# A change to a kernel

A Trainium2 kernel in Tile for eight cores. Each change is traced through the code before it is run; then its result is given, and at the end why.

## The inputs

From the reference program:

~~~python
kernel_name = 'mk_conv_preact_d2_conv_nchw128_3c73a5'
~~~

The reference program's inputs, by name, type and shape, before any split over the cores:

~~~text
x: bfloat16 [8, 128, 256, 256]
L0_conv_theta_s: bfloat16 [128, 2]
L0_conv_w_dw: bfloat16 [128]
L0_conv_w_pw: bfloat16 [128, 128]
L1_conv_w_c1: bfloat16 [128, 512]
L1_conv_b_c1: bfloat16 [128]
L1_conv_bn1_g: bfloat16 [128]
L1_conv_bn1_b: bfloat16 [128]
L1_conv_dw_w: bfloat16 [128, 1, 3, 3]
L1_conv_dw_b: bfloat16 [128]
L1_conv_gn_g: bfloat16 [128]
L1_conv_gn_b: bfloat16 [128]
L1_conv_pw1_w: bfloat16 [128, 128]
L1_conv_pw1_b: bfloat16 [128]
L1_conv_pw2_w: bfloat16 [128, 128]
L1_conv_pw2_b: bfloat16 [128]
L1_conv_w_c2: bfloat16 [512, 128]
L1_conv_b_c2: bfloat16 [512]
L1_conv_bn2_g: bfloat16 [512]
L1_conv_bn2_b: bfloat16 [512]
~~~

## The kernel

This version passes the check below. Parts that the changes do not touch are left out, as marked.

~~~python
import numpy as np
import concourse.bass as bass
from concourse import mybir
from concourse.libnrt import (
    PhysicalAddress,
    get_dma_mask_from_physical,
    logical_to_physical_core_id,
)
f32 = mybir.dt.float32
bf = mybir.dt.bfloat16
A = mybir.ActivationFunctionType
ALU = mybir.AluOpType
ET = mybir.EngineType
PSUM = bass.MemoryType.PSUM
GROUPS = [list(range(8))]
NBLK = 32
ORD = {ET.PE, ET.Activation, ET.DVE, ET.Pool}
HW = 65536
CH = 8192
def input_shard_spec():
    return {"x": (("core_a", "core_b", "hbm"), None, None, None)}
def _consts():
# ... lines 23 to 28 left out
    for g in range(4):
        for m in range(128):
            o = 32 * g + m % 32
            selg[o - o % 4 : o - o % 4 + 4, g, m] = 0.25
    e32 = (c[:, None] % 32 == np.arange(32)[None, :]).astype(np.float32)
    g4 = (c[:, None] // 4 == c[None, :] // 4).astype(np.float32) / 4.0
    return sel.reshape(128, 512), selg.reshape(128, 512), e32, g4, np.eye(128, dtype=np.float32)
def kernel(tc, ins, outs):
    nc = tc.nc
    V, S, T, PL = nc.vector, nc.scalar, nc.tensor, nc.gpsimd
    out = outs[0]
    xin = ins["x"][:, :, :, :].rearrange("n c h w -> (n c) h w")
    sel_np, selg_np, e32_np, g4_np, id_np = _consts()
    def cload(tile, arr, name):
        t = nc.inline_tensor(np.ascontiguousarray(arr, dtype=np.float32), name=name)
        nc.gpsimd.dma_start(tile, t[:, :])
    with tc.tile_pool(name="const", bufs=1) as cp, tc.tile_pool(name="big", bufs=1) as bp:
        B = bp.tile([128, NBLK, 2048], bf, name="B")
        ident = cp.tile([128, 128], bf, name="ident")
        ph = cp.tile([128, 128], bf, name="ph")
        mh = cp.tile([128, 128], bf, name="mh")
        g4 = cp.tile([128, 128], bf, name="g4")
        ones = cp.tile([128, 128], f32, name="ones")
        pw2T = cp.tile([128, 128], bf, name="pw2T")
        c2f = cp.tile([128, 4, 128], f32, name="c2f")
        c2b = cp.tile([128, 4, 128], bf, name="c2b")
        wc2 = cp.tile([128, 4, 128], bf, name="wc2")
        Wg1 = cp.tile([128, 4, 128], bf, name="Wg1")
        W1s = cp.tile([128, 4, 128], bf, name="W1s")
        D2 = cp.tile([128, 9, 32], bf, name="D2")
        vec = cp.tile([128, 160], f32, name="vec")
        vused = [0]
        def nv(n=1):
            a = vused[0]
            vused[0] += n
            assert vused[0] <= 160
            return vec[:, a : a + n]
        def rstd_of(var, eps):
            r = nv()
            V.tensor_scalar(r, var, eps, None, op0=ALU.add)
            PL.tensor_tensor(r, r, mhalf[:, 0:1], op=ALU.pow)
            return r
        mhalf = nv(5)
        V.memset(mhalf, -0.5)
        dbq = nv(4)
        A12 = nv(2)
        A3 = nv()
        bn1g, bn1b = nv(), nv()
        bn2g, bn2b = nv(4), nv(4)
        with tc.tile_pool(name="early", bufs=1) as ep, tc.tile_pool(name="stream", bufs=3) as sp, tc.tile_pool(
            name="psA", bufs=2, space=PSUM
        ) as pp:
            def pspair():
                return pp.tile([128, 2, 512], f32, name="ppair", tag="ppair", bufs=4)
            def two():
                a, b = pspair(), pspair()
                return (a, b), (lambda i: (a, b)[i // 2][:, i % 2, :])
            selg = ep.tile([128, 4, 128], bf, name="selg")
            Wq0 = ep.tile([128, 4, 128], bf, name="Wq0")
            selb = ep.tile([128, 4, 128], bf, name="selb")
            e32 = ep.tile([128, 32], bf, name="e32")
            D = ep.tile([128, 2, 2, 32], bf, name="D")
            DL = ep.tile([128, 2, 32], bf, name="DL")
            DR = ep.tile([128, 2, 32], bf, name="DR")
            cb = ep.tile([128, 1], mybir.dt.int32, name="cb")
            idf = ep.tile([128, 16], f32, name="idf")
            idx = ep.tile([128, 16], mybir.dt.int32, name="idx")
            ms = ep.tile([128, 4], f32, name="ms")
            wt = ep.tile([128, 4], f32, name="wt")
            W0wd = ep.tile([128, 128], bf, name="W0wd")
            Wp = ep.tile([128, 4, 128], f32, name="Wp")
            W0s = ep.tile([128, 128], bf, name="W0s")
            Wq = ep.tile([128, 4, 128], bf, name="Wq")
            stx = ep.tile([128, 128, 6], f32, name="stx")
            raw = ep.tile([128, 128 * 8], bf, name="raw")
            svec = ep.tile([128, 64], bf, name="svec")
            sv = ep.tile([128, 64], f32, name="sv")
            with tc.manual_schedule(engines=ORD):
                th = svec[:, 0:2]
                nc.sync.dma_start(th, ins["L0_conv_theta_s"][:, :])
                FL = ep.tile([128, 514], bf, name="FL")
                xch = ins["x"][:, :, :, :].rearrange("n c h w -> (n c) (h w)")
                def ends_load(f):
                    V.memset(FL[:, 257 * f : 257 * f + 257], 0.0)
                    nc.sync.dma_start(FL[:, 257 - 257 * f : 514 - 257 * f], xch[:, (HW - 257) * f : (HW - 257) * f + 257])
                ends_load(0)
                PL.iota(cb[:], pattern=[[0, 1]], base=0, channel_multiplier=HW)
                cload(e32[:], e32_np, "ce32")
                cload(ident[:], id_np, "cid")
                V.tensor_scalar(ms[:, 0:2], th, 0.0, None, op0=ALU.is_gt)
                V.tensor_scalar(ms[:, 2:4], ms[:, 0:2], -1.0, 1.0, op0=ALU.mult, op1=ALU.add)
# ... lines 120 to 123 left out
                V.scalar_tensor_tensor(base, my, -256.0, own, op0=ALU.mult, op1=ALU.add)
                V.tensor_tensor(base, base, mx, op=ALU.subtract)
                V.tensor_scalar(idf[:, 0:1], base, 257.0, None, op0=ALU.add)
                for k in range(1, 8):
                    V.tensor_scalar(idf[:, k : k + 1], base, float(k * CH), None, op0=ALU.add)
                V.tensor_scalar(idf[:, 8:9], base, 257.0 + CH // 2, None, op0=ALU.add)
                V.tensor_copy(idx[:, 0:9], idf[:, 0:9])
                V.tensor_tensor(wt[:, 2:4], ms[:, 0:2], th, op=ALU.subtract)
                V.tensor_scalar(wt[:, 0:2], wt[:, 2:4], -1.0, 1.0, op0=ALU.mult, op1=ALU.add)
                for dy in range(2):
                    for dx in range(2):
                        V.tensor_scalar(
                            D[:, dy, dx, :], e32[:], wt[:, 2 * dy : 2 * dy + 1], wt[:, 2 * dx + 1 : 2 * dx + 2],
                            op0=ALU.mult, op1=ALU.mult,
                        )
                    V.tensor_scalar(DL[:, dy, :], D[:, dy, 0, :], ms[:, 3:4], None, op0=ALU.mult)
                    V.tensor_scalar(DR[:, dy, :], D[:, dy, 1, :], ms[:, 1:2], None, op0=ALU.mult)
                case = ep.tile([128, 4], f32, name="case")
                for i in range(4):
                    a_, b_ = ms[:, 2 - 2 * (i // 2) : 3 - 2 * (i // 2)], ms[:, 3 - 2 * (i % 2) : 4 - 2 * (i % 2)]
                    V.tensor_tensor(case[:, i : i + 1], a_, b_, op=ALU.mult)
                def ends(dst, f):
                    for i in range(4):
                        o = 257 - 256 * (i // 2) - i % 2
                        sl, cs = FL[:, o : o + 257], case[:, i : i + 1]
                        if i == 0:
                            V.tensor_scalar(dst, sl, cs, None, op0=ALU.mult)
                        else:
                            V.scalar_tensor_tensor(dst, sl, cs, dst, op0=ALU.mult, op1=ALU.add)
                xflat = ins["x"][:, :, :, :].rearrange("n c h w -> (n c h w)").rearrange("(e u) -> e u", u=1)
                def gather(dst, i):
                    PL.indirect_dma_start(
                        dst,
                        None,
                        xflat,
                        bass.IndirectOffsetOnAxis(ap=idx[:, i : i + 1], axis=0),
                        oob_is_err=False,
                    )
                chunks = []
                def load_chunk(k):
                    xc = sp.tile([128, 8456], bf, name="xc", tag="xc")
                    if k == 0:
                        gather(xc[:, 257 : 257 + CH // 2], 0)
                        gather(xc[:, 257 + CH // 2 : CH + 257], 8)
                        ends(xc[:, 0:257], 0)
                    elif k == 7:
                        gather(xc[:, 0:CH], 7)
                        ends(xc[:, CH : CH + 257], 1)
                        V.memset(xc[:, CH + 257 : CH + 258], 0.0)
                    else:
                        gather(xc[:, 0 : CH + 257], k)
                    return xc
                OH = ep.tile([128, 8, 64], bf, name="OH")
                chunks.append(load_chunk(0))
                chunks.append(load_chunk(1))
                def vload(col, name, n=1):
                    src = ins[name]
                    if n == 1:
                        nc.scalar.dma_start(svec[:, col : col + 1], src[:].rearrange("(c u) -> c u", u=1))
                    else:
                        nc.scalar.dma_start(svec[:, col : col + n], src[:].rearrange("(b c) -> c b", c=128))
                names = [
                    ("L0_conv_w_dw", 1),
                    ("L1_conv_dw_b", 1),
                    ("L1_conv_gn_g", 1),
                    ("L1_conv_gn_b", 1),
                    ("L1_conv_pw1_b", 1),
                    ("L1_conv_bn1_g", 1),
                    ("L1_conv_bn1_b", 1),
                    ("L1_conv_bn2_g", 4),
                    ("L1_conv_bn2_b", 4),
                ]
                col, vc = 2, {}
                for nm, n in names:
                    vc[nm] = (col, n)
                    vload(col, nm, n)
                    col += n
                dwc = col
                nc.scalar.dma_start(
                    svec[:, dwc : dwc + 9], ins["L1_conv_dw_w"][:, :, :, :].rearrange("c u a b -> c (u a b)")
                )
                ncol = dwc + 9
                cload(OH[:].rearrange("p a b -> p (a b)"), np.repeat(np.eye(128, 8), 64, axis=1), "coh")
                cload(ph[:], id_np * 0.5, "cph")
                cload(mh[:], id_np * -0.5, "cmh")
                cload(selb[:].rearrange("p a b -> p (a b)"), sel_np, "csel")
                cload(selg[:].rearrange("p a b -> p (a b)"), selg_np, "cselg")
                cload(g4[:], g4_np, "cg4")
                rw = lambda i, n=1: raw[:, 128 * i : 128 * (i + n)]
                nc.scalar.dma_start(rw(0), ins["L0_conv_w_pw"][:, :])
                nc.scalar.dma_start(rw(1, 4), ins["L1_conv_w_c1"][:, :])
                nc.scalar.dma_start(rw(5), ins["L1_conv_pw1_w"][:, :])
                nc.scalar.dma_start(rw(6), ins["L1_conv_pw2_w"][:, :])
                nc.scalar.dma_start(wc2[:], ins["L1_conv_w_c2"][:, :].rearrange("(b p) c -> p b c", p=128))
                V.tensor_copy(sv[:, 0:2], svec[:, 0:2])
                V.tensor_copy(sv[:, 2:ncol], svec[:, 2:ncol])
                V.memset(ones[:], 1.0 / 512.0)
                def vv(nm):
                    c0, n = vc[nm]
                    return sv[:, c0 : c0 + n]
                wyx = ep.tile([128, 2, 3], f32, name="wyx")
                tmp6 = ep.tile([128, 2, 3], f32, name="tmp6")
                for k in range(3):
                    V.tensor_scalar(wyx[:, :, k], sv[:, 0:2], -1.0, float(-(k - 1)), op0=ALU.mult, op1=ALU.add)
                V.tensor_scalar(tmp6[:], wyx[:], -1.0, None, op0=ALU.mult)
                V.tensor_tensor(wyx[:], wyx[:], tmp6[:], op=ALU.max)
                V.tensor_scalar(wyx[:], wyx[:], -1.0, 1.0, op0=ALU.mult, op1=ALU.add)
                V.tensor_scalar(wyx[:], wyx[:], 0.0, None, op0=ALU.max)
                tap = ep.tile([128, 9], f32, name="tap")
                for ky in range(3):
                    V.tensor_scalar(tap[:, 3 * ky : 3 * ky + 3], wyx[:, 1, :], wyx[:, 0, ky : ky + 1], None, op0=ALU.mult)
                pt = pspair()
                T.matmul(pt[:, 0, 0:128], rw(0), ident[:], start=True, stop=True)
                for i in range(4):
                    T.matmul(pt[:, 1, 128 * i : 128 * i + 128], rw(1 + i), ident[:], start=True, stop=True)
                T.matmul(pt[:, 0, 128:256], rw(5), ident[:], start=True, stop=True)
                T.matmul(pt[:, 0, 256:384], rw(6), ident[:], start=True, stop=True)
                V.tensor_scalar(W0wd[:], pt[:, 0, 0:128], vv("L0_conv_w_dw"), None, op0=ALU.mult)
                V.tensor_copy(pw2T[:], pt[:, 0, 256:384])
                band = ep.tile([128, 4, 128], f32, name="band")
                V.tensor_copy(band[:].rearrange("p a b -> p (a b)"), pt[:, 1, :])
                hs = ep.tile([128, 4, 128], f32, name="hs")
                for i, (u, w, o) in enumerate(
                    [(0, 1, ALU.add), (2, 3, ALU.add), (0, 1, ALU.subtract), (2, 3, ALU.subtract)]
                ):
                    V.tensor_tensor(hs[:, i, :], band[:, u, :], band[:, w, :], op=o)
                V.tensor_tensor(Wp[:, 0, :], hs[:, 0, :], hs[:, 1, :], op=ALU.add)
                V.tensor_tensor(Wp[:, 1, :], hs[:, 0, :], hs[:, 1, :], op=ALU.subtract)
                V.tensor_tensor(Wp[:, 2, :], hs[:, 2, :], hs[:, 3, :], op=ALU.add)
                V.tensor_tensor(Wp[:, 3, :], hs[:, 2, :], hs[:, 3, :], op=ALU.subtract)
                V.tensor_scalar(Wp[:], Wp[:], 0.5, None, op0=ALU.mult)
                pw1T = ep.tile([128, 128], f32, name="pw1T")
                V.tensor_copy(pw1T[:], pt[:, 0, 128:256])
                w1r = ep.tile([128, 128], bf, name="w1r")
                V.tensor_scalar(w1r[:], pw1T[:], vv("L1_conv_gn_g"), None, op0=ALU.mult)
                w1rf = ep.tile([128, 128], f32, name="w1rf")
                V.tensor_copy(w1rf[:], w1r[:])
                rhs2 = ep.tile([128, 2], f32, name="rhs2")
                V.tensor_copy(rhs2[:, 0:1], vv("L1_conv_dw_b"))
                V.memset(rhs2[:, 1:2], 1.0)
                p2, p3 = pspair(), pspair()
                for g in range(4):
                    T.matmul(p2[:, 0, 128 * g : 128 * g + 128], selb[:, g, :], w1r[:], start=True, stop=True)
                T.matmul(p2[:, 1, 0:2], w1rf[:], rhs2[:], start=True, stop=True)
                T.matmul(p2[:, 1, 2:3], pw1T[:], vv("L1_conv_gn_b"), start=True, stop=True)
                for g in range(4):
                    T.matmul(p3[:, 0, g : g + 1], selb[:, g, :], svec[:, vc["L1_conv_dw_b"][0] : vc["L1_conv_dw_b"][0] + 1], start=True, stop=True)
                V.tensor_copy(Wg1[:].rearrange("p a b -> p (a b)"), p2[:, 0, :])
                V.tensor_copy(A12, p2[:, 1, 0:2])
                V.tensor_scalar(A3, p2[:, 1, 2:3], vv("L1_conv_pw1_b"), None, op0=ALU.add)
                V.tensor_copy(dbq, p3[:, 0, 0:4])
                V.tensor_copy(bn1g, vv("L1_conv_bn1_g"))
                V.tensor_copy(bn1b, vv("L1_conv_bn1_b"))
                V.tensor_copy(bn2g, vv("L1_conv_bn2_g"))
                V.tensor_copy(bn2b, vv("L1_conv_bn2_b"))
                for t9 in range(9):
                    V.tensor_scalar(D2[:, t9, :], e32[:], sv[:, dwc + t9 : dwc + t9 + 1], None, op0=ALU.mult)
                pw0 = pspair()
                for g in range(4):
                    T.matmul(pw0[:, 0, 128 * g : 128 * g + 128], selb[:, g, :], W0wd[:], start=True, stop=True)
                V.tensor_copy(Wq0[:].rearrange("p a b -> p (a b)"), pw0[:, 0, :])
                wed = ep.tile([128, 8], f32, name="wed")
                for i, (ax, k) in enumerate([(0, 0), (0, 2), (1, 0), (1, 2)]):
                    V.tensor_copy(wed[:, i : i + 1], wyx[:, ax, k : k + 1])
                for i, (ky, kx) in enumerate([(0, 0), (0, 2), (2, 0), (2, 2)]):
                    V.tensor_scalar(wed[:, 4 + i : 5 + i], tap[:, 3 * ky + kx : 3 * ky + kx + 1], -1.0, None, op0=ALU.mult)
                EO = ep.tile([128, 128], bf, name="EO")
                V.memset(EO[:], 0.0)
                ACT_STAT = (5, 13, 21)
                as1 = ep.tile([128, 3], f32, name="as1")
                as2 = ep.tile([128, 3], f32, name="as2")
                n1 = 0
                for k in range(8):
                    xc = chunks[k]
                    if k == 7:
                        tst = ep.tile([128, 6], f32, name="tst")
                        V.bn_stats(tst[:], xc[:, CH : CH + 258])
                        pre = nv(2)
# ... lines 302 to 308 left out
                    for j in range(4):
                        b = 4 * k + j
                        pss, pq = two()
                        for n4 in range(4):
                            for g in range(4):
                                for q in range(4):
# ... lines 315 to 321 left out
                                    if c0:
                                        parts.append((DL[:, dy, :], 0, 1))
                                    if c1 < 64:
                                        parts.append((DR[:, dy, :], 63, 64))
                                    for i_, (W_, e0, e1) in enumerate(parts):
                                        T.matmul(
                                            pv[:, :, e0:e1],
# ... lines 329 to 335 left out
                        if b not in ACT_STAT:
                            for r in range(4):
                                V.bn_stats(stx[:, n1, :], xblk[:, 512 * r : 512 * r + 512])
                                n1 += 1
                        for h in range(2):
                            S.activation(
                                B[:, b, 1024 * h : 1024 * h + 1024], pss[h][:].rearrange("p a b -> p (a b)"), A.Identity
                            )
                        if b in ACT_STAT:
                            ai = ACT_STAT.index(b)
                            S.activation(B[:, 30, :], xblk, A.Identity, accum_out=as1[:, ai : ai + 1])
                            S.activation(B[:, 31, :], xblk, A.Square, accum_out=as2[:, ai : ai + 1])
                    if k == 2:
                        ends_load(1)
                    if k + 2 < 8:
                        chunks.append(load_chunk(k + 2))
                def group_stats(me, lhs, eps):
                    n = len(lhs)
                    hl = ep.tile([128, 4], bf, name="hl")
                    V.tensor_copy(hl[:, 0:2], me)
                    V.tensor_tensor(hl[:, 2:4], me, hl[:, 0:2], op=ALU.subtract)
                    pg = pspair()
                    for i in range(n):
                        T.matmul(pg[:, 0, 4 * i : 4 * i + 4], lhs[i], hl[:], start=True, stop=True)
                    gm, vr, rs = nv(2 * n).rearrange("p (s g) -> p s g", s=2), nv(n), nv(n)
                    V.tensor_reduce(
                        gm, pg[:, 0, 0 : 4 * n].rearrange("p (g h s) -> p s g h", h=2, s=2), axis=mybir.AxisListType.X, op=ALU.add
                    )
                    V.tensor_tensor(vr, gm[:, 0, :], gm[:, 0, :], op=ALU.mult)
                    V.tensor_tensor(vr, gm[:, 1, :], vr, op=ALU.subtract)
                    V.tensor_scalar(vr, vr, 0.0, eps, op0=ALU.max, op1=ALU.add)
                    PL.tensor_tensor(rs, vr, mhalf[:, 0:n], op=ALU.pow)
                    return gm[:, 0, :], rs
                def hilo(mean):
                    hl = ep.tile([128, 2], bf, name="hl2")
                    V.tensor_copy(hl[:, 0:1], mean)
                    V.tensor_tensor(hl[:, 1:2], mean, hl[:, 0:1], op=ALU.subtract)
                    return hl
                mv = nv(2)
# ... lines 375 to 379 left out
                for g in range(4):
                    V.tensor_scalar(Wq[:, g, :], Wq0[:, g, :], r5[:, g : g + 1], None, op0=ALU.mult)
                V.tensor_scalar(W0s[:], W0wd[:], r1, None, op0=ALU.mult)
                edb = ep.tile([128, 8], bf, name="edb")
                V.tensor_scalar(edb[:], wed[:], mu1, None, op0=ALU.mult)
                hl1 = hilo(mu1)
                bias0 = nv()
                def edge(dst, j, n):
                    T.matmul(dst, EO[:], OH[:, j, 0:n], start=False, stop=False)
                sm = ep.tile([128, 80], f32, name="sm")
                sq = ep.tile([128, 24], f32, name="sq")
                ns = nq = 0
                ne, pend = 0, []
                def bn2(b):
                    nonlocal ne
                    for r in range(4):
                        V.bn_stats(stx[:, ne, :], B[:, b, 512 * r : 512 * r + 512])
                        ne += 1
                for k in range(8):
                    xr = sp.tile([128, 8456], bf, name="xc", tag="xc")[:, 0:8192].rearrange("p (r c) -> p r c", c=256)
                    for j in range(4):
                        nc.sync.dma_start(xr[:, 8 * j : 8 * j + 8, :], xin[:, 32 * k + 8 * j : 32 * k + 8 * j + 8, :])
                    for jj in range(2):
                        step = []
                        for j in (2 * jj, 2 * jj + 1):
# ... lines 405 to 407 left out
                            for g in range(4):
                                if g == 3 and b == 0:
                                    pw = pspair()
                                    T.matmul(pw[0:8, 0, 0:128], edb[:], W0s[:], start=True, stop=True)
                                    V.tensor_copy(EO[0:8, :], pw[0:8, 0, 0:128])
                                    T.matmul(pw[:, 1, 0:2], W0s[:], hl1[:], start=True, stop=True)
                                    nb0 = nv()
                                    V.tensor_reduce(nb0, pw[:, 1, 0:2], axis=mybir.AxisListType.X, op=ALU.add)
# ... lines 416 to 435 left out
                            if kind != "C":
                                for q in range(4):
                                    T.matmul(pq(q), ident[:], xb[:, :, 64 * q : 64 * q + 64], start=False, stop=True)
                            step.append((b, kind, pss, xb))
                        (b0, _, ps0, xb0), (b1, kind, ps1, xb1) = step
                        xq = xb0.rearrange("p r (q c) -> p q r c", q=4)
# ... lines 442 to 449 left out
                        for h in range(2):
                            acc = {}
                            if kind == "D":
                                acc = dict(accum_out=sm[:, ns : ns + 1])
                                ns += 1
                            S.activation(view(b1)[:, 2 * h : 2 * h + 2], pv(ps1[h]), A.Identity, **acc)
                        while pend:
                            bn2(pend.pop())
# ... lines 458 to 463 left out
                        if kind == "E":
                            pend.append(b1)
                while pend:
                    bn2(pend.pop())
# ... lines 468 to 479 left out
                for p in range(4):
                    V.tensor_scalar(W1s[:, p, :], Wp[:, p, :], r2, None, op0=ALU.mult)
                mb2 = nv()
                V.tensor_tensor(mb2, mu2, bias0, op=ALU.subtract)
                hl2 = hilo(mb2)
                pk = pspair()
                for p in range(4):
                    T.matmul(pk[:, 0, 0:2], W1s[:, p, :], hl2[:], start=(p == 0), stop=(p == 3))
                kneg = nv()
                V.tensor_reduce(kneg, pk[:, 0, 0:2], axis=mybir.AxisListType.X, op=ALU.add)
        with tc.tile_pool(name="late", bufs=1) as lp:
            G = lp.tile([128, 8, 2048], bf, name="G")
            sth = lp.tile([128, 32, 6], f32, name="sth")
            every1 = lp.tile([128, 8, 2], f32, name="every1")
            mine1 = lp.tile([128, 2], f32, name="mine1")
            every2 = lp.tile([128, 8, 8], f32, name="every2")
            mine2 = lp.tile([128, 8], f32, name="mine2")
            with tc.tile_pool(name="hp", bufs=1) as hp:
                H = hp.tile([128, 130, 130], bf, name="H")
                PL.memset(H[:, 0:1, :], 0.0)
                PL.memset(H[:, 129:130, :], 0.0)
                PL.memset(H[:, :, 0:1], 0.0)
                PL.memset(H[:, :, 129:130], 0.0)
                def hint(k):
                    return H[:, 1 + 16 * k : 17 + 16 * k, 1:129]
                with tc.tile_pool(name="psB", bufs=2, space=PSUM) as pp:
                    def pspair():
                        return pp.tile([128, 2, 512], f32, name="ppair2", tag="ppair2", bufs=4)
                    def two():
                        a, b = pspair(), pspair()
                        return (a, b), (lambda i: (a, b)[i // 2][:, i % 2, :])
                    with tc.manual_schedule(engines=ORD):
                        for k in range(8):
                            pss, pq = two()
                            for j in range(4):
# ... lines 515 to 523 left out
                                if j % 2:
                                    for jj in (j - 1, j):
                                        V.bn_stats(sth[:, 4 * k + jj, :], pq(jj))
                                    S.activation(
                                        hint(k)[:, 8 * (j // 2) : 8 * (j // 2) + 8, :],
                                        pss[j // 2][:].rearrange("p j (r w) -> p (j r) w", w=128),
                                        A.Identity,
                                    )
                        pt2 = pspair()
                        for i in range(4):
                            T.matmul(pt2[:, 0, 128 * i : 128 * i + 128], wc2[:, i, :], ident[:], start=True, stop=True)
                        mv3 = nv(2)
                        V.bn_aggr(mv3, sth[:].rearrange("p a b -> p (a b)"))
                        V.tensor_tensor(mine1[:, 0:1], mv3[:, 0:1], kneg, op=ALU.subtract)
                        V.scalar_tensor_tensor(
                            mine1[:, 1:2], mine1[:, 0:1], mine1[:, 0:1], mv3[:, 1:2], op0=ALU.mult, op1=ALU.add
# ... lines 540 to 545 left out
                    with tc.manual_schedule(engines=ORD):
# ... lines 547 to 551 left out
                        vr = nv()
                        V.scalar_tensor_tensor(vr, tot[:, 0:1], tot[:, 0:1], tot[:, 1:2], op0=ALU.mult, op1=ALU.subtract)
                        V.tensor_scalar(vr, vr, -1.0, 0.0, op0=ALU.mult, op1=ALU.max)
                        rb1 = rstd_of(vr, 1e-5)
                        sc1, bi1 = nv(), nv()
                        V.tensor_tensor(sc1, rb1, bn1g, op=ALU.mult)
                        V.tensor_tensor(bi1, tot[:, 0:1], kneg, op=ALU.add)
                        V.tensor_tensor(bi1, bi1, sc1, op=ALU.mult)
                        V.tensor_tensor(bi1, bn1b, bi1, op=ALU.subtract)
                        def gelu1(k):
                            S.activation(hint(k), hint(k), A.Gelu, scale=sc1, bias=bi1)
                        gelu1(0)
                        gelu1(1)
                        sto = sth[:].rearrange("p (g k) s -> p g k s", g=4)
                        for k in range(8):
                            if k < 6:
                                gelu1(k + 2)
                            pss, pq = two()
                            for n9, t9 in enumerate([4, 0, 1, 2, 3, 5, 6, 7, 8]):
                                dy, dx = t9 // 3, t9 % 3
                                for g in range(4):
                                    for q in range(4):
                                        T.matmul(
                                            pq(g)[32 * q : 32 * q + 32],
                                            D2[32 * g : 32 * g + 32, t9, :],
                                            H[32 * g : 32 * g + 32, 16 * k + dy : 16 * k + dy + 16, 32 * q + dx : 32 * q + dx + 32],
                                            start=(n9 == 0),
# ... lines 579 to 581 left out
                            for h in range(2):
                                for g in (2 * h, 2 * h + 1):
                                    V.bn_stats(sto[:, g, k, :], pq(g))
                                S.activation(
                                    G[:, k, 1024 * h : 1024 * h + 1024], pss[h][:].rearrange("p a b -> p (a b)"), A.Identity
                                )
                        mo = nv(8)
# ... lines 589 to 591 left out
                        mm = nv(8)
                        V.tensor_tensor(mm[:, 0:4], mov[:, :, 0], dbq, op=ALU.add)
                        V.tensor_tensor(mm[:, 4:8], mm[:, 0:4], mm[:, 0:4], op=ALU.mult)
                        V.tensor_tensor(mm[:, 4:8], mm[:, 4:8], mov[:, :, 1], op=ALU.add)
# ... lines 596 to 608 left out
                with tc.tile_pool(name="psC", bufs=1, space=PSUM) as pc, tc.tile_pool(name="ttp", bufs=1) as ttp:
                    TT = [ttp.tile([128, 8, 130], bf, name=f"TT{i}") for i in range(2)]
                    for t_ in TT:
                        V.memset(t_[:, :, 128:129], 1.0)
                    gram = pc.tile([128, 512], f32, name="gram")
                    def pw1(k):
                        pss = [pc.tile([128, 2, 512], f32, name="pw", tag="pw", bufs=2) for _ in range(2)]
# ... lines 616 to 633 left out
                    def residual(i):
                        for e in (0, 1):
                            k, j = i // 2, 2 * (i % 2) + e
                            pz = pc.tile([128, 512], f32, name="pz", tag="pz", bufs=2)
                            dst = G[:, k, 512 * j : 512 * j + 512]
                            T.matmul(pz[:], pw2T[:], dst, start=True, stop=True)
                            V.tensor_tensor(
                                dst.rearrange("p (r c) -> p r c", c=128),
                                pz[:].rearrange("p (r c) -> p r c", c=128),
                                H[:, 1 + 16 * k + 4 * j : 5 + 16 * k + 4 * j, 1:129],
                                op=ALU.add,
                            )
                    def flip(i):
                        k, h = i // 2, i % 2
                        pt = pc.tile([128, 8, 128], bf, name="pt", tag="pt", bufs=1)
                        for m in range(8):
                            o = 1024 * h + 128 * m
                            T.transpose(pt[:, m, :], G[:, k, o : o + 128], ident[:])
                        if i % 3 == 2:
                            V.tensor_copy(TT[i % 2][:, :, 0:128], pt[:])
                        else:
                            S.activation(TT[i % 2][:, :, 0:128], pt[:], A.Identity)
                    def gram_add(i):
                        tt = TT[i % 2]
                        for m in range(8):
                            T.matmul(
                                gram[:, 0:129],
                                tt[:, m, 0:128],
                                tt[:, m, 0:129],
                                start=(i == 0 and m == 0),
                                stop=(i == 15 and m == 7),
                            )
                    with tc.manual_schedule(engines=ORD):
# ... lines 667 to 676 left out
                        gsb = ttp.tile([128, 129], f32, name="gsb")
                        V.tensor_scalar(gsb[:], gram[:, 0:129], 1.0 / 16384.0, None, op0=ALU.mult)
                        pbs = [pc.tile([128, 2, 512], f32, name="pw", tag="pw", bufs=2) for _ in range(2)]
# ... lines 680 to 710 left out
            with tc.tile_pool(name="fin", bufs=1) as fp, tc.tile_pool(name="psD", bufs=1, space=PSUM) as pd:
                ring = fp.tile([128, 7, 2048], bf, name="ring")
                U = [[fp.tile([128, 512], bf, name=f"U{j}{i}") for i in range(4)] for j in range(2)]
                SG = {(0, 0): "++++", (0, 1): "++--", (1, 0): "+-+-", (1, 1): "+--+"}
                def pbank(i):
                    return pd.tile([128, 512], f32, name=f"pc{i}", tag=f"pc{i}")
                def c2(b):
                    rhs = G[:, b // 4, 512 * (b % 4) : 512 * (b % 4) + 512]
                    for i in range(4):
                        pz = pbank(i)
                        T.matmul(pz[:], c2b[:, i, :], rhs, start=True, stop=True)
                        S.activation(U[b % 2][i][:], pz[:], A.Gelu, scale=sc2[:, i : i + 1], bias=bi2[:, i : i + 1])
                def idwt(b):
                    blk = B[:, b, :].rearrange("p (r a w d) -> p a d r w", a=2, d=2, w=128)
                    for a in range(2):
                        po = pd.tile([128, 2, 512], f32, name=f"po{a}", tag=f"po{a}")
# ... lines 727 to 743 left out
                with tc.collective(replica_groups=GROUPS, shared_outs=[ring[:]], sems=9) as cc:
                    for arm in tc.SwitchCoreId([ET.Pool, ET.SP], n=256):
                        par = arm.node_id_4 & 1
                        me = arm.logical % 8
                        base = arm.logical % 128 - me
                        def phys(r):
                            return logical_to_physical_core_id(base + r, par, trn_type="TRN2")
                        if me == 0:
# ... lines 752 to 771 left out
                        else:
                            pa = PhysicalAddress.from_phys(phys(0))
                            m = get_dma_mask_from_physical(phys(me), phys(0))
                            for b in range(NBLK):
                                if b:
                                    cc.wait_inc(cc.sems[8], 1, block_collective=True)
                                cc.remote_dma(
                                    ring[:, me - 1, :],
# ... lines 780 to 786 left out
~~~

## The check

Each version is built for the chip and then run in the instruction-level simulator with its race detector on. The run must end, and the outputs must be finite and agree with the reference within bounds. A version can fail by a data race, a semaphore race, a deadlock, NaN or inf, wrong values, a read of memory that it has not written, or a refusal by the build. The simulator fills memory that was never written with NaN and refuses most reads of bytes that still belong to an earlier tile. Tile gives a tile its slot at its first write; tiles of one tag take their slots in the order in which the code first writes them, while other ready work may be reordered; a deadlock over slots is found when the kernel is built.

## Change 1, to the kernel above

~~~diff
--- before.py
+++ after.py
@@ -179,9 +179,9 @@
                 def vload(col, name, n=1):
                     src = ins[name]
                     if n == 1:
-                        nc.scalar.dma_start(svec[:, col : col + 1], src[:].rearrange("(c u) -> c u", u=1))
+                        nc.sync.dma_start(svec[:, col : col + 1], src[:].rearrange("(c u) -> c u", u=1))
                     else:
-                        nc.scalar.dma_start(svec[:, col : col + n], src[:].rearrange("(b c) -> c b", c=128))
+                        nc.sync.dma_start(svec[:, col : col + n], src[:].rearrange("(b c) -> c b", c=128))
                 names = [
                     ("L0_conv_w_dw", 1),
                     ("L1_conv_dw_b", 1),
@@ -199,7 +199,7 @@
                     vload(col, nm, n)
                     col += n
                 dwc = col
-                nc.scalar.dma_start(
+                nc.sync.dma_start(
                     svec[:, dwc : dwc + 9], ins["L1_conv_dw_w"][:, :, :, :].rearrange("c u a b -> c (u a b)")
                 )
                 ncol = dwc + 9
@@ -209,84 +209,88 @@
                 cload(selb[:].rearrange("p a b -> p (a b)"), sel_np, "csel")
                 cload(selg[:].rearrange("p a b -> p (a b)"), selg_np, "cselg")
                 cload(g4[:], g4_np, "cg4")
+                chunks.append(load_chunk(2))
                 rw = lambda i, n=1: raw[:, 128 * i : 128 * (i + n)]
-                nc.scalar.dma_start(rw(0), ins["L0_conv_w_pw"][:, :])
-                nc.scalar.dma_start(rw(1, 4), ins["L1_conv_w_c1"][:, :])
-                nc.scalar.dma_start(rw(5), ins["L1_conv_pw1_w"][:, :])
-                nc.scalar.dma_start(rw(6), ins["L1_conv_pw2_w"][:, :])
-                nc.scalar.dma_start(wc2[:], ins["L1_conv_w_c2"][:, :].rearrange("(b p) c -> p b c", p=128))
-                V.tensor_copy(sv[:, 0:2], svec[:, 0:2])
-                V.tensor_copy(sv[:, 2:ncol], svec[:, 2:ncol])
-                V.memset(ones[:], 1.0 / 512.0)
+                nc.sync.dma_start(rw(0), ins["L0_conv_w_pw"][:, :])
+                nc.sync.dma_start(rw(1, 4), ins["L1_conv_w_c1"][:, :])
+                nc.sync.dma_start(rw(5), ins["L1_conv_pw1_w"][:, :])
+                nc.sync.dma_start(rw(6), ins["L1_conv_pw2_w"][:, :])
+                nc.sync.dma_start(wc2[:], ins["L1_conv_w_c2"][:, :].rearrange("(b p) c -> p b c", p=128))
+                PL.tensor_copy(sv[:, 0:2], svec[:, 0:2])
+                PL.tensor_copy(sv[:, 2:ncol], svec[:, 2:ncol])
+                PL.memset(ones[:], 1.0 / 512.0)
                 def vv(nm):
                     c0, n = vc[nm]
                     return sv[:, c0 : c0 + n]
                 wyx = ep.tile([128, 2, 3], f32, name="wyx")
                 tmp6 = ep.tile([128, 2, 3], f32, name="tmp6")
                 for k in range(3):
-                    V.tensor_scalar(wyx[:, :, k], sv[:, 0:2], -1.0, float(-(k - 1)), op0=ALU.mult, op1=ALU.add)
-                V.tensor_scalar(tmp6[:], wyx[:], -1.0, None, op0=ALU.mult)
-                V.tensor_tensor(wyx[:], wyx[:], tmp6[:], op=ALU.max)
-                V.tensor_scalar(wyx[:], wyx[:], -1.0, 1.0, op0=ALU.mult, op1=ALU.add)
-                V.tensor_scalar(wyx[:], wyx[:], 0.0, None, op0=ALU.max)
+                    PL.tensor_scalar(wyx[:, :, k], sv[:, 0:2], -1.0, float(-(k - 1)), op0=ALU.mult, op1=ALU.add)
+                PL.tensor_scalar(tmp6[:], wyx[:], -1.0, None, op0=ALU.mult)
+                PL.tensor_tensor(wyx[:], wyx[:], tmp6[:], op=ALU.max)
+                PL.tensor_scalar(wyx[:], wyx[:], -1.0, 1.0, op0=ALU.mult, op1=ALU.add)
+                PL.tensor_scalar(wyx[:], wyx[:], 0.0, None, op0=ALU.max)
                 tap = ep.tile([128, 9], f32, name="tap")
                 for ky in range(3):
-                    V.tensor_scalar(tap[:, 3 * ky : 3 * ky + 3], wyx[:, 1, :], wyx[:, 0, ky : ky + 1], None, op0=ALU.mult)
-                pt = pspair()
-                T.matmul(pt[:, 0, 0:128], rw(0), ident[:], start=True, stop=True)
-                for i in range(4):
-                    T.matmul(pt[:, 1, 128 * i : 128 * i + 128], rw(1 + i), ident[:], start=True, stop=True)
-                T.matmul(pt[:, 0, 128:256], rw(5), ident[:], start=True, stop=True)
-                T.matmul(pt[:, 0, 256:384], rw(6), ident[:], start=True, stop=True)
-                V.tensor_scalar(W0wd[:], pt[:, 0, 0:128], vv("L0_conv_w_dw"), None, op0=ALU.mult)
-                V.tensor_copy(pw2T[:], pt[:, 0, 256:384])
+                    PL.tensor_scalar(tap[:, 3 * ky : 3 * ky + 3], wyx[:, 1, :], wyx[:, 0, ky : ky + 1], None, op0=ALU.mult)
+                w1r = ep.tile([128, 128], bf, name="w1r")
+                w1rf = ep.tile([128, 128], f32, name="w1rf")
+                pw1T = ep.tile([128, 128], f32, name="pw1T")
                 band = ep.tile([128, 4, 128], f32, name="band")
-                V.tensor_copy(band[:].rearrange("p a b -> p (a b)"), pt[:, 1, :])
                 hs = ep.tile([128, 4, 128], f32, name="hs")
-                for i, (u, w, o) in enumerate(
-                    [(0, 1, ALU.add), (2, 3, ALU.add), (0, 1, ALU.subtract), (2, 3, ALU.subtract)]
-                ):
-                    V.tensor_tensor(hs[:, i, :], band[:, u, :], band[:, w, :], op=o)
-                V.tensor_tensor(Wp[:, 0, :], hs[:, 0, :], hs[:, 1, :], op=ALU.add)
-                V.tensor_tensor(Wp[:, 1, :], hs[:, 0, :], hs[:, 1, :], op=ALU.subtract)
-                V.tensor_tensor(Wp[:, 2, :], hs[:, 2, :], hs[:, 3, :], op=ALU.add)
-                V.tensor_tensor(Wp[:, 3, :], hs[:, 2, :], hs[:, 3, :], op=ALU.subtract)
-                V.tensor_scalar(Wp[:], Wp[:], 0.5, None, op0=ALU.mult)
-                pw1T = ep.tile([128, 128], f32, name="pw1T")
-                V.tensor_copy(pw1T[:], pt[:, 0, 128:256])
-                w1r = ep.tile([128, 128], bf, name="w1r")
-                V.tensor_scalar(w1r[:], pw1T[:], vv("L1_conv_gn_g"), None, op0=ALU.mult)
-                w1rf = ep.tile([128, 128], f32, name="w1rf")
-                V.tensor_copy(w1rf[:], w1r[:])
                 rhs2 = ep.tile([128, 2], f32, name="rhs2")
-                V.tensor_copy(rhs2[:, 0:1], vv("L1_conv_dw_b"))
-                V.memset(rhs2[:, 1:2], 1.0)
-                p2, p3 = pspair(), pspair()
-                for g in range(4):
-                    T.matmul(p2[:, 0, 128 * g : 128 * g + 128], selb[:, g, :], w1r[:], start=True, stop=True)
-                T.matmul(p2[:, 1, 0:2], w1rf[:], rhs2[:], start=True, stop=True)
-                T.matmul(p2[:, 1, 2:3], pw1T[:], vv("L1_conv_gn_b"), start=True, stop=True)
-                for g in range(4):
-                    T.matmul(p3[:, 0, g : g + 1], selb[:, g, :], svec[:, vc["L1_conv_dw_b"][0] : vc["L1_conv_dw_b"][0] + 1], start=True, stop=True)
-                V.tensor_copy(Wg1[:].rearrange("p a b -> p (a b)"), p2[:, 0, :])
-                V.tensor_copy(A12, p2[:, 1, 0:2])
-                V.tensor_scalar(A3, p2[:, 1, 2:3], vv("L1_conv_pw1_b"), None, op0=ALU.add)
-                V.tensor_copy(dbq, p3[:, 0, 0:4])
-                V.tensor_copy(bn1g, vv("L1_conv_bn1_g"))
-                V.tensor_copy(bn1b, vv("L1_conv_bn1_b"))
-                V.tensor_copy(bn2g, vv("L1_conv_bn2_g"))
-                V.tensor_copy(bn2b, vv("L1_conv_bn2_b"))
-                for t9 in range(9):
-                    V.tensor_scalar(D2[:, t9, :], e32[:], sv[:, dwc + t9 : dwc + t9 + 1], None, op0=ALU.mult)
-                pw0 = pspair()
-                for g in range(4):
-                    T.matmul(pw0[:, 0, 128 * g : 128 * g + 128], selb[:, g, :], W0wd[:], start=True, stop=True)
-                V.tensor_copy(Wq0[:].rearrange("p a b -> p (a b)"), pw0[:, 0, :])
                 wed = ep.tile([128, 8], f32, name="wed")
-                for i, (ax, k) in enumerate([(0, 0), (0, 2), (1, 0), (1, 2)]):
-                    V.tensor_copy(wed[:, i : i + 1], wyx[:, ax, k : k + 1])
-                for i, (ky, kx) in enumerate([(0, 0), (0, 2), (2, 0), (2, 2)]):
-                    V.tensor_scalar(wed[:, 4 + i : 5 + i], tap[:, 3 * ky + kx : 3 * ky + kx + 1], -1.0, None, op0=ALU.mult)
+                def prep_a():
+                    pt = pspair()
+                    T.matmul(pt[:, 0, 0:128], rw(0), ident[:], start=True, stop=True)
+                    for i in range(4):
+                        T.matmul(pt[:, 1, 128 * i : 128 * i + 128], rw(1 + i), ident[:], start=True, stop=True)
+                    T.matmul(pt[:, 0, 128:256], rw(5), ident[:], start=True, stop=True)
+                    T.matmul(pt[:, 0, 256:384], rw(6), ident[:], start=True, stop=True)
+                    S.activation(W0wd[:], pt[:, 0, 0:128], A.Identity, scale=vv("L0_conv_w_dw"))
+                    S.activation(pw2T[:], pt[:, 0, 256:384], A.Identity)
+                    S.activation(band[:].rearrange("p a b -> p (a b)"), pt[:, 1, :], A.Identity)
+                    for i, (u, w, o) in enumerate(
+                        [(0, 1, ALU.add), (2, 3, ALU.add), (0, 1, ALU.subtract), (2, 3, ALU.subtract)]
+                    ):
+                        PL.tensor_tensor(hs[:, i, :], band[:, u, :], band[:, w, :], op=o)
+                    PL.tensor_tensor(Wp[:, 0, :], hs[:, 0, :], hs[:, 1, :], op=ALU.add)
+                    PL.tensor_tensor(Wp[:, 1, :], hs[:, 0, :], hs[:, 1, :], op=ALU.subtract)
+                    PL.tensor_tensor(Wp[:, 2, :], hs[:, 2, :], hs[:, 3, :], op=ALU.add)
+                    PL.tensor_tensor(Wp[:, 3, :], hs[:, 2, :], hs[:, 3, :], op=ALU.subtract)
+                    PL.tensor_scalar(Wp[:], Wp[:], 0.5, None, op0=ALU.mult)
+                    S.activation(pw1T[:], pt[:, 0, 128:256], A.Identity)
+                    PL.tensor_scalar(w1r[:], pw1T[:], vv("L1_conv_gn_g"), None, op0=ALU.mult)
+                    PL.tensor_copy(w1rf[:], w1r[:])
+                    PL.tensor_copy(rhs2[:, 0:1], vv("L1_conv_dw_b"))
+                    PL.memset(rhs2[:, 1:2], 1.0)
+                def prep_b():
+                    p2, p3 = pspair(), pspair()
+                    for g in range(4):
+                        T.matmul(p2[:, 0, 128 * g : 128 * g + 128], selb[:, g, :], w1r[:], start=True, stop=True)
+                    T.matmul(p2[:, 1, 0:2], w1rf[:], rhs2[:], start=True, stop=True)
+                    T.matmul(p2[:, 1, 2:3], pw1T[:], vv("L1_conv_gn_b"), start=True, stop=True)
+                    for g in range(4):
+                        T.matmul(p3[:, 0, g : g + 1], selb[:, g, :], svec[:, vc["L1_conv_dw_b"][0] : vc["L1_conv_dw_b"][0] + 1], start=True, stop=True)
+                    S.activation(Wg1[:].rearrange("p a b -> p (a b)"), p2[:, 0, :], A.Identity)
+                    S.activation(A12, p2[:, 1, 0:2], A.Identity)
+                    S.activation(A3, p2[:, 1, 2:3], A.Identity, bias=vv("L1_conv_pw1_b"))
+                    S.activation(dbq, p3[:, 0, 0:4], A.Identity)
+                    PL.tensor_copy(bn1g, vv("L1_conv_bn1_g"))
+                    PL.tensor_copy(bn1b, vv("L1_conv_bn1_b"))
+                    PL.tensor_copy(bn2g, vv("L1_conv_bn2_g"))
+                    PL.tensor_copy(bn2b, vv("L1_conv_bn2_b"))
+                def prep_c():
+                    pw0 = pspair()
+                    for g in range(4):
+                        T.matmul(pw0[:, 0, 128 * g : 128 * g + 128], selb[:, g, :], W0wd[:], start=True, stop=True)
+                    S.activation(Wq0[:].rearrange("p a b -> p (a b)"), pw0[:, 0, :], A.Identity)
+                    for i, (ax, k) in enumerate([(0, 0), (0, 2), (1, 0), (1, 2)]):
+                        PL.tensor_copy(wed[:, i : i + 1], wyx[:, ax, k : k + 1])
+                    for i, (ky, kx) in enumerate([(0, 0), (0, 2), (2, 0), (2, 2)]):
+                        PL.tensor_scalar(wed[:, 4 + i : 5 + i], tap[:, 3 * ky + kx : 3 * ky + kx + 1], -1.0, None, op0=ALU.mult)
+                    for t9 in range(9):
+                        PL.tensor_scalar(D2[:, t9, :], e32[:], sv[:, dwc + t9 : dwc + t9 + 1], None, op0=ALU.mult)
                 EO = ep.tile([128, 128], bf, name="EO")
                 V.memset(EO[:], 0.0)
                 ACT_STAT = (5, 13, 21)
@@ -345,10 +349,16 @@
                             ai = ACT_STAT.index(b)
                             S.activation(B[:, 30, :], xblk, A.Identity, accum_out=as1[:, ai : ai + 1])
                             S.activation(B[:, 31, :], xblk, A.Square, accum_out=as2[:, ai : ai + 1])
+                        if b == 3:
+                            prep_a()
+                        if b == 7:
+                            prep_b()
+                        if b == 11:
+                            prep_c()
                     if k == 2:
                         ends_load(1)
-                    if k + 2 < 8:
-                        chunks.append(load_chunk(k + 2))
+                    if k + 3 < 8:
+                        chunks.append(load_chunk(k + 3))
                 def group_stats(me, lhs, eps):
                     n = len(lhs)
                     hl = ep.tile([128, 4], bf, name="hl")
~~~

### Trace

1. The diff in order, without judgement.
   - Hunk 1: `vload` moves its two DMA forms from `nc.scalar` to `nc.sync`; destination `svec`.
   - Hunk 2: the `L1_conv_dw_w` load of `svec[:, dwc : dwc + 9]` moves to `nc.sync`.
   - Hunk 3a: `chunks.append(load_chunk(2))` is added ahead of the weight loads (tag `xc`, `bufs=3`); the loads of `raw` and `wc2` move to `nc.sync`.
   - Hunk 3b: `sv`, `ones`, `wyx`, `tmp6`, `tap` are now written by `PL`.
   - Hunk 3c: the weight preparation becomes `prep_a`, `prep_b`, `prep_c`; PSUM evacuations become `S.activation`, SBUF arithmetic becomes `PL`. Tiles `w1r`, `w1rf`, `pw1T`, `band`, `hs`, `rhs2`, `wed` stay outside the functions. Tag `ppair` (4 buffers of two banks) is used at new points.
   - Hunk 4: the calls run at b == 3, 7, 11; the prefetch distance goes from 2 to 3.

2. Chunk indices. Before the loop `chunks` holds 0, 1, 2. At k=0 the append is `load_chunk(3)`, at k=2 `load_chunk(5)`, at k=4 `load_chunk(7)`; at k=5, `k + 3 < 8` is false. Each append lands at index k+3, so `xc = chunks[k]` finds the right tile on every trip, the last included.

3. Slots of `xc`. Chunks 0, 1, 2 fill the three slots, and chunk 3 needs chunk 0's slot. Does anything Pool must do for chunk 0 sit behind that gather? `load_chunk(3)` is written after all four blocks of k=0, so the PE reads, the `V.bn_stats(stx[:, n1, :], xblk...)` reads and any ACT reads of chunk 0 precede it. In the middle, chunk 5 takes chunk 2's slot at the end of k=2, after block 11. Chunk 7 takes chunk 4's slot after block 19. The first `xr` of the second pass takes chunk 5's slot, long finished. No first write precedes the accessors it waits for.

4. `FL` for the last chunk. `ends(xc[:, CH : CH + 257], 1)` now runs one trip earlier, at k=4. Is the f=1 load already there? `if k == 2: ends_load(1)` precedes it by two trips. That call rewrites `FL`, which `load_chunk(0)` read through `ends(xc[:, 0:257], 0)`, a read already written in program order; Tile tracks both the RAW and the WAR. The V writes into chunk 7's tile wait for chunk 4's readers; V's own reads of chunk 4 stand earlier on its queue. The early load is covered.

5. Values read before being written. `sv[:, 0:2]` and `sv[:, 2:ncol]` copy `svec`, written by the sync DMAs above; Tile supplies the waits for whole completion. `wyx` is built from `sv`, and `tap` from `wyx`. In `prep_a`, `rw(...)` and `ident` come from issued DMAs; `W0wd`, `pw2T`, `band`, `pw1T` are written from `pt`; `hs`, `Wp`, `w1r`, `w1rf` follow; both columns of `rhs2` are filled. `prep_b` at b=7 reads `selb`, `w1r`, `w1rf`, `rhs2`, `pw1T`, all written by b=3 or by `cload`. `prep_c` at b=11 reads `W0wd`, `wyx`, `tap`, `e32`, `sv`. Every name has its writer first.

6. Does the first pass consume a postponed result? Its printed stationary operands are `DL` and `DR`, built before the loop by V. Apart from `prep_c`'s own read of `W0wd`, `Wq0`, `W0wd` and `wed` are read at `Wq[:, g, :]`, `W0s` and `edb`, after the loop. `D2`, `A12`, `A3`, `dbq`, `Wg1`, `pw2T` have no printed reader before b=11. Lines 302 to 308, 315 to 321 and 329 to 335 are left out, so their operands cannot be read here.

7. Python scope. `prep_c` binds `k` in `for i, (ax, k) in enumerate`; does it disturb the block loop's `k`? It is local to the function, so `if k == 2` and `load_chunk(k + 3)` still see the chunk number. `pt`, `p2`, `p3`, `pw0` become local; no printed line outside uses those early tiles afterwards, the later `pt` in `flip` being its own. Each function is called exactly once, since b takes each value from 0 to 31 once.

8. Engine legality. The Trainium skill says GpSimd cannot touch PSUM. The new PL operands are `sv`, `svec`, `ones`, `wyx`, `tmp6`, `tap`, `band`, `hs`, `Wp`, `pw1T`, `w1r`, `w1rf`, `rhs2`, `wed`, `D2`, `e32` and slices of `vec`, all from SBUF pools. The reads of `pt`, `p2`, `p3`, `pw0` are all by `S`, which may read PSUM. `scale=vv("L0_conv_w_dw")` and `bias=vv("L1_conv_pw1_b")` are fp32 `[128, 1]` slices, the pointer form the skill describes for ACTIVATE. On Pool, add, subtract, max and mult are ordinary elementwise work; whether each `tensor_scalar` with a pointer scalar is accepted there the Trainium skill does not say, and the printed passing code shows only `PL.tensor_tensor`, `iota` and `memset`. That stays a small residual risk.

9. PSUM rotation. b=0 takes pairs 0 and 1, b=1 takes 2 and 3, b=2 takes 0 and 1, b=3 takes 2 and 3. `pt` then takes pair 0, freed by the first of block 2's two `A.Identity` activations, which precede on ACT. b=4 takes 1 and 2, so pair 2 waits for the first of block 3's activations, also earlier. b=5 takes 3 and 0, so pair 0 waits for the last ACT read of `pt`, `S.activation(pw1T[:], ...)`, queued before block 4's. At b=7, `p2` and `p3` follow block 7's pairs and are first written in that order. Two buffers ahead of each request belong to work already queued, so no circle forms.

10. Queue cycles under `manual_schedule`. Pool at b=3 waits for ACT (`band`, `pw1T`), ACT waits for PE (`pt`), PE waits for blocks 0 to 3 on chunk 0 and for raw DMAs on sync. Chunk 0 was gathered earlier on Pool. At b=7, PE waits for `w1r` and `w1rf` on Pool, which stand after `band` and before the chunk 3 gather; that gather waits for k=0 readers. At b=11 the PE needs `W0wd`, written by ACT at b=3. Block 12 needs chunk 3, gathered at the end of k=0. All edges point backwards in program order. The moved sync DMAs target untouched columns of `ep` and `cp` tiles and wait for no later work.

11. Accumulation and numbers. Matmul flags and columns are unchanged: every group in `pt`, `p2`, `p3`, `pw0` is a single `start=True, stop=True` matmul, so a `first_mm` that clears bits over the bank leaves finished data intact. `A.Identity` with a scale gives the same product as the former multiply, rounded to bf16 once; the bias form gives the same sum for `A3`. ScalarE and GpSimd elementwise arithmetic is fp32, so `wyx` and `Wp` keep their precision.

12. Pool neighbours. GpSimd's cores are not ordered among themselves across partitions. The new PL chains, such as `hs` to `Wp` or `tmp6` to `wyx`, read the partitions the same core wrote, all tiles spanning 128 partitions from 0. Cross-partition readers are PE matmuls, which are cross-engine and get semaphores from Tile.

13. Weighing. No certain fault appears. The riskiest new access is the chunk 7 prefetch at k=4, closed by `if k == 2: ends_load(1)` and by chunk 4's readers preceding the append. What remains is an unseen early reader or a builder refusal of a Pool form. The forecast is a pass.

Verdict before the run: it passes the check (chance of passing: 85 in 100).

### Result

The version was refused by the build.

~~~text
AssertionError: tensor_tensor on nc.gpsimd: max with in0 dt.float32, in1 dt.float32 and out dt.float32 has no Pool-engine datapath: with a floating-point out the Pool engine runs only pow, or add, subtract and mult on floating-point inputs (neuron-cc: NCC_IBIR766 "the Pool engine only supports pow/add/subtract/mult for float TensorTensor", or NCC_IXCG966 / NCC_IXCG083 when in0 is a 32- or 64-bit integer); use nc.vector.tensor_tensor
~~~

## Trying a fix

The message refuses a `tensor_tensor` on `nc.gpsimd` with op `max`, float32 inputs and float32 output: with a floating-point output Pool has only pow, add, subtract and mult there. The change moved the `wyx` chain from `V` to `PL`. Its line `PL.tensor_tensor(wyx[:], wyx[:], tmp6[:], op=ALU.max)` takes the larger of `wyx` and its negative, both f32 tiles, to form an absolute value. Step 8 counted max as ordinary Pool work. The repair can supply the same maximum on an engine that has it, and the message names `nc.vector.tensor_tensor`. Only this line needs to return; the rest of the chain stays on Pool. The other `PL.tensor_tensor` lines, for `hs` and `Wp`, use add and subtract on f32, and the older ones use pow. The later `ALU.max` is a `tensor_scalar`, which this message does not cover.

~~~diff
--- before.py
+++ after.py
@@ -228,5 +228,5 @@
                     PL.tensor_scalar(wyx[:, :, k], sv[:, 0:2], -1.0, float(-(k - 1)), op0=ALU.mult, op1=ALU.add)
                 PL.tensor_scalar(tmp6[:], wyx[:], -1.0, None, op0=ALU.mult)
-                PL.tensor_tensor(wyx[:], wyx[:], tmp6[:], op=ALU.max)
+                V.tensor_tensor(wyx[:], wyx[:], tmp6[:], op=ALU.max)
                 PL.tensor_scalar(wyx[:], wyx[:], -1.0, 1.0, op0=ALU.mult, op1=ALU.add)
                 PL.tensor_scalar(wyx[:], wyx[:], 0.0, None, op0=ALU.max)
~~~

VectorE ran this maximum before the change, so the refused form is gone. The new handover goes from Pool to V and back. The Pool work before it needs fresh `xc` slots, issued loads and earlier V results, so no circle forms. Tile supplies both waits, and no tile is added. The main risk is a second refusal hidden behind the first, most of all for the `PL.tensor_scalar` with `ALU.max`, or a conflict with a left-out line. A pass is more likely. Chance of passing: 82 in 100.

The patched version passed the check.

The pass confirms that returning this one `max` to `V` cures the refusal, and that the check accepts the remaining Pool forms, the `tensor_scalar` with `ALU.max` included. The rest of the change stays. Given up is one Pool instruction: `V` now waits there for Pool's `tmp6`, ahead of the first block's statistics. No other printed line needs mending. The run tested the moved loads and the deeper prefetch together, not each alone, and the patched version was not run on a chip.

## Why change 1 failed

The rule comes from the builder's message: with a floating-point output, a Pool `tensor_tensor` takes pow, or add, subtract and mult on floating-point inputs. It is a rule about the instruction, its op and its dtypes, not about where the operands lie. In the passing kernel this line stood on `V`, so the rule never applied to it.

On a chip. The build refuses this version, so no program exists and nothing reaches a chip.

The trace in hindsight. Step 8 went wrong. It stated "On Pool, add, subtract, max and mult are ordinary elementwise work", which puts max among the supported operations without support. The doubt it kept was aimed at `tensor_scalar` with a pointer scalar, a form that the patched version still has on Pool and that passed. The step noted that the printed passing code shows only `PL.tensor_tensor`, `iota` and `memset` for Pool compute. Reading the op of the two printed `tensor_tensor` calls gives `ALU.pow` in both, which supports none of the newly moved ops. An `ALU.max` on float tiles among adds and subtracts was the place to stop.

Step 13 rests on that statement, so its "No certain fault appears" is false too. It called the chunk 7 prefetch the riskiest new access, but it did leave room for a builder refusal of a Pool form, which is what happened.

To carry over. When a change moves `tensor_tensor` from the Vector engine to Pool, check each instruction's ALU op against its dtypes, not only its memory: with a floating-point output Pool takes pow, or add, subtract and mult on floating-point inputs, and refuses max.
